# A change to a kernel

A Trainium2 kernel in Tile for eight cores. Each change is traced through the code before it is run; then its result is given, and at the end why.

## The inputs

From the reference program:

~~~python
kernel_name = 'mk_xattn_seq_d1_seqx_r4_2646a0'
~~~

The reference program's inputs, by name, type and shape, before any split over the cores:

~~~text
x: bfloat16 [2, 1024, 256]
ctx_1024: bfloat16 [2, 77, 256]
L0_xattn_sa_wq: bfloat16 [256, 256]
L0_xattn_sa_bq: bfloat16 [256]
L0_xattn_sa_wk: bfloat16 [256, 256]
L0_xattn_sa_bk: bfloat16 [256]
L0_xattn_sa_wv: bfloat16 [256, 256]
L0_xattn_sa_bv: bfloat16 [256]
L0_xattn_sa_wo: bfloat16 [256, 256]
L0_xattn_sa_bo: bfloat16 [256]
L0_xattn_ca_wq: bfloat16 [256, 256]
L0_xattn_ca_bq: bfloat16 [256]
L0_xattn_ca_wk: bfloat16 [256, 256]
L0_xattn_ca_bk: bfloat16 [256]
L0_xattn_ca_wv: bfloat16 [256, 256]
L0_xattn_ca_bv: bfloat16 [256]
L0_xattn_ca_wo: bfloat16 [256, 256]
L0_xattn_ca_bo: bfloat16 [256]
L0_xattn_ln1_g: bfloat16 [256]
L0_xattn_ln1_b: bfloat16 [256]
L0_xattn_ln2_g: bfloat16 [256]
L0_xattn_ln2_b: bfloat16 [256]
L0_xattn_ln3_g: bfloat16 [256]
L0_xattn_ln3_b: bfloat16 [256]
L0_xattn_router_w: bfloat16 [256, 8]
L0_xattn_router_b: bfloat16 [8]
L0_xattn_e_w1: bfloat16 [8, 256, 1024]
L0_xattn_e_b1: bfloat16 [8, 1024]
L0_xattn_e_w2: bfloat16 [8, 1024, 256]
L0_xattn_e_b2: bfloat16 [8, 256]
~~~

## The kernel

This version passes the check below. Lines that stand in the diff are not repeated here, as marked.

~~~python
import numpy as np
import ml_dtypes
import concourse.bass as bass
import concourse.tile as tile
from concourse import mybir
BF = mybir.dt.bfloat16
F32 = mybir.dt.float32
U32 = mybir.dt.uint32
AF = mybir.ActivationFunctionType
ALU = mybir.AluOpType
D, H, HD, FF, E = 256, 16, 16, 1024, 8
SK = 77
CAP = 64
NEG = -1.0e30
def input_shard_spec():
    return {
        "x": ("core_a", None, None),
        "ctx_1024": ("core_a", None, None),
    }
def _tables():
    p = np.arange(128)
    cols = {}
    cols["i32"] = (p[:, None] == np.arange(32)[None, :]).astype(np.float32)
    cols["tri"] = (p[:, None] < p[None, :]).astype(np.float32) + 128.0 * np.eye(128)
    cols["iota"] = np.tile(128 + np.arange(CAP)[None, :], (128, 1))
    ind = np.zeros((128, 8, CAP))
    for f in range(8):
        ind[f, f, :] = 1.0
    cols["ind"] = ind.reshape(128, 8 * CAP)
    cols["mask8"] = np.where(p[:, None] // 16 == np.arange(8)[None, :], 0.25, 0.0)
    off, parts, o = {}, [], 0
    for k, v in cols.items():
        off[k] = (o, o + v.shape[1])
        o += v.shape[1]
        parts.append(v)
    tab = np.concatenate(parts, axis=1).astype(ml_dtypes.bfloat16)
    k = np.arange(128)
    msk = np.stack(
        [
            np.where((p[:, None] < 32) & (k[None, :] > 4 * p[:, None] + r), NEG, 0.0)
            for r in range(4)
        ]
    ).astype(ml_dtypes.bfloat16)
    return tab, off, msk, np.eye(128).astype(ml_dtypes.bfloat16)
def kernel(tc, ins, outs):
    nc = tc.nc
    I = {k.replace("L0_xattn_", ""): v[tuple(slice(None) for _ in v.shape)] for k, v in ins.items()}
    out = outs[0][:, :, :]
    tab_np, off, msk_np, id_np = _tables()
# ... lines 50 to 67 stand in the diff
        r_pe = nc.tensor.partition_id() % 4
# ... lines 69 to 82 stand in the diff
            i = CN.index(name)
            with nc.allow_non_contiguous_dma(reason="small bias columns"):
                eng.dma_start(out=cols[:, 2 * i : 2 * i + 2], in_=I[name].rearrange("(k p) -> p k", p=128))
# ... lines 86 to 157 stand in the diff
        wu = pbig()
        for i in range(6):
            nc.tensor.matmul(wu[:, i % 2, :], zer[:, 0:128], zer[:], start=True, stop=True)
        xT = S([128, 2, 1024], name="xT")
# ... lines 162 to 232 stand in the diff
            on = S([128, H, HD], name="on" + nm)
# ... lines 234 to 258 stand in the diff
            mv, rstd = ln_stats(y[:], nm)
            z = S([128, D], name="z" + nm)
# ... lines 261 to 272 stand in the diff
            xn = S([128, D], name="xn" + nm)
            nc.gpsimd.tensor_tensor(xn[:], xg[:], b, ALU.add)
            return xn
        def cross(t, zT):
            nm = f"c{t}"
            q2 = S([128, 2, 128], name="q2" + nm)
            ps = psm([128, 2, 128])
            for m in range(2):
                for k in range(2):
# ... lines 282 to 287 stand in the diff
                for a in range(8):
                    nc.tensor.matmul(Sp[0:SK, a // 4, (a % 4) * 128 : (a % 4 + 1) * 128], K2[:, m, a, :], q2[:, m, :], start=True, stop=True)
# ... lines 290 to 300 stand in the diff
            for k in range(2):
                nc.tensor.matmul(ps[:], zT[:, k, :], F["rw"][:, k, :], start=(k == 0), stop=(k == 1))
            lg = S([128, E], F32, name="lg" + nm)
            nc.vector.tensor_tensor(lg[:], ps[:], F["rb"][:], ALU.add)
            mx = S([128, E], F32, name="mx" + nm)
# ... lines 306 to 311 stand in the diff
            for h in range(2):
# ... lines 313 to 318 stand in the diff
                cs = slice(256 * h, 256 * h + 256)
                for k in range(2):
# ... lines 321 to 330 stand in the diff
            nc.vector.tensor_scalar(den[:], th[:], -1.0, 1.0, ALU.mult, ALU.add)
            rd = S([128, E], F32, name="rd" + nm)
# ... lines 333 to 390 stand in the diff
                cc.remote_dma_broadcast_einops(ev[:], yo[:], remote_sem=recv, repeat="R p f -> S p R f")
# ... lines 392 to 464 stand in the diff
~~~

## The check

Each version is built for the chip and then run in the instruction-level simulator with its race detector on. The run must end, and the outputs must be finite and agree with the reference within bounds. A version can fail by a data race, a semaphore race, a deadlock, NaN or inf, wrong values, a read of memory that it has not written, or a refusal by the build. The simulator fills memory that was never written with NaN and refuses most reads of bytes that still belong to an earlier tile. Tile gives a tile its slot at its first write; tiles of one tag take their slots in the order in which the code first writes them, while other ready work may be reordered; a deadlock over slots is found when the kernel is built.

## Change 1, to the kernel above

~~~diff
--- before.py
+++ after.py
@@ -50,18 +50,21 @@
     tab_d = nc.inline_tensor(tab_np, name="ctab")
     msk_d = nc.inline_tensor(msk_np, name="cmask")
     id_d = nc.inline_tensor(id_np, name="cident")
+    ET = mybir.EngineType
     psS_cm = tc.psum_pool(name="psS", bufs=2)
     with (
         tc.sbuf_pool(name="sb", bufs=1) as sb,
         tc.psum_pool(name="psC", bufs=1) as psC,
+        tc.manual_schedule(engines={ET.PE, ET.Activation, ET.DVE, ET.Pool, ET.SP}),
     ):
         psS = psS_cm.__enter__()
-        def S(shape, dt=BF, name=None):
-            return sb.tile(shape, dt, name=name, tag=name)
+        st, F, W, R = {}, {}, {}, {}
+        def S(shape, dt=BF, name=None, bufs=None):
+            return sb.tile(shape, dt, name=name, tag=name, bufs=bufs)
         def pbig(dt=F32, shape=(128, 2, 512)):
             return psS.tile(list(shape), dt, name="big", tag="big")
-        def pcb():
-            return psC.tile([128, 2, 512], F32, name="cb", tag="cb")
+        def pcb(dt=F32, shape=(128, 2, 512)):
+            return psC.tile(list(shape), dt, name="cb", tag="cb")
         def psm(shape, dt=F32):
             return psC.tile(shape, dt, name="sm", tag="sm")
         r_act = nc.scalar.partition_id() % 4
@@ -69,14 +72,14 @@
         x = I["x"][0]
         x_sb = S([128, 8, D], name="x_sb")
         xv = x.rearrange("(j p) d -> p j d", p=128)
+        identt = S([128, 128], name="ident")
+        ident = identt[:]
         nc.sync.dma_start(out=x_sb[:, 0:4, :], in_=xv[:, 0:4, :])
-        identt = S([128, 128], name="ident")
         nc.scalar.dma_start(out=identt[:], in_=id_d[:, :])
-        ident = identt[:]
         def loadw(eng, name):
             t = S([128, 2, D], name=name)
             eng.dma_start(out=t[:], in_=I[name].rearrange("(k p) n -> p k n", p=128))
-            return t
+            W[name] = t
         cols = S([128, 16], name="cols")
         CN = ["sa_bq", "sa_bk", "ca_bq", "ca_bk", "ln1_g", "ln1_b", "ln2_g", "ln2_b"]
         def loadcol(eng, name):
@@ -86,72 +89,74 @@
         def loadrow(eng, name, n=D):
             t = S([128, n], name=name + "_r")
             eng.dma_start(out=t[:], in_=I[name].unsqueeze(0).broadcast_to([128, n]))
-            return t
-        W, R = {}, {}
-        W["sa_wk"] = loadw(nc.sync, "sa_wk")
-        W["sa_wq"] = loadw(nc.scalar, "sa_wq")
+            R[name] = t
+        loadw(nc.scalar, "sa_wq")
+        loadw(nc.sync, "sa_wk")
+        loadcol(nc.gpsimd, "sa_bq")
         loadcol(nc.gpsimd, "sa_bk")
-        loadcol(nc.gpsimd, "sa_bq")
         tab = S([128, tab_np.shape[1]], name="tab")
-        nc.sync.dma_start(out=tab[:], in_=tab_d[:, :])
         def T(k):
             return tab[:, off[k][0] : off[k][1]]
+        zer = S([128, 512], name="zer")
+        nc.vector.memset(zer[:], 0.0)
+        dum = S([128, 1], F32, name="dum")
+        nc.scalar.activation(dum[:], zer[:, 0:1], AF.Exp)
+        nc.sync.dma_start(out=tab[:], in_=tab_d[:, :])
         mskt = S([128, 128], name="mskt")
         nc.scalar.dma_start(out=mskt[:], in_=msk_d[bass.ds(r_act, 1)][0])
-        W["sa_wv"] = loadw(nc.sync, "sa_wv")
-        R["sa_bv"] = loadrow(nc.gpsimd, "sa_bv")
         nc.sync.dma_start(out=x_sb[:, 4:8, :], in_=xv[:, 4:8, :])
+        loadw(nc.sync, "sa_wv")
+        loadrow(nc.gpsimd, "sa_bv")
         xq = S([128, 2, D], name="xq")
         xqv = x.rearrange("(t p r) d -> r p t d", r=4, t=2)
         nc.scalar.dma_start(out=xq[:], in_=xqv[bass.ds(r_act, 1)][0])
-        W["sa_wo"] = loadw(nc.sync, "sa_wo")
+        loadw(nc.sync, "sa_wo")
         ctx_sb = S([SK, D], name="ctx_sb")
         nc.sync.dma_start(out=ctx_sb[:], in_=I["ctx_1024"][0])
         for n in ["ca_wk", "ca_wv", "ca_wq", "ca_wo"]:
-            W[n] = loadw(nc.sync, n)
-        R["sa_bo"] = loadrow(nc.gpsimd, "sa_bo")
+            loadw(nc.sync, n)
+        V = S([128, 8, H, 17], name="V")
+        V2 = S([SK, H, 17], name="V2")
+        mhalf = S([128, 1], F32, name="mhalf")
+        nc.gpsimd.memset(mhalf[:], -0.5)
+        nc.gpsimd.memset(V[:, :, :, 16:17], 1.0)
+        nc.gpsimd.memset(V2[:, :, 16:17], 1.0)
+        loadrow(nc.gpsimd, "sa_bo")
         for n in ["ca_bk", "ca_bq", "ln1_g", "ln1_b", "ln2_g", "ln2_b"]:
             loadcol(nc.gpsimd, n)
         for n in ["ca_bv", "ln1_g", "ln1_b", "ca_bo", "ln2_g", "ln2_b", "ln3_g", "ln3_b"]:
-            R[n] = loadrow(nc.gpsimd, n)
+            loadrow(nc.gpsimd, n)
         rw = S([128, 2, E], name="rw")
         nc.sync.dma_start(out=rw[:], in_=I["router_w"].rearrange("(k p) n -> p k n", p=128))
-        R["router_b"] = loadrow(nc.sync, "router_b", E)
+        loadrow(nc.sync, "router_b", E)
+        b1s = S([64, 128], name="b1s")
+        nc.sync.dma_start(out=b1s[:], in_=I["e_b1"].rearrange("e (f p) -> (e f) p", p=128))
         w1, w2 = [], []
         for c in range(4):
             a = S([128, 2, 2, FF], name=f"w1_{c}")
             nc.sync.dma_start(out=a[:], in_=I["e_w1"][2 * c : 2 * c + 2].rearrange("e (k p) f -> p e k f", p=128))
             w1.append(a)
-        b1t = S([128, E, 128], name="b1t")
-        nc.vector.memset(b1t[:], 0.0)
-        nc.sync.dma_start(out=b1t[0:8, :, :], in_=I["e_b1"].rearrange("e (f p) -> f e p", p=128))
+        b2t = S([128, 4, D], name="b2t")
+        b2v = I["e_b2"].rearrange("(c h) d -> h c d", h=2)
+        for hh in range(2):
+            nc.sync.dma_start(out=b2t[64 * hh : 64 * hh + 64], in_=b2v[hh].unsqueeze(0).broadcast_to([64, 4, D]))
         for c in range(4):
             b = S([128, 2, 8, D], name=f"w2_{c}")
             nc.sync.dma_start(out=b[:], in_=I["e_w2"][2 * c : 2 * c + 2].rearrange("e (f p) d -> p e f d", p=128))
             w2.append(b)
-        b2t = S([128, 4, D], name="b2t")
-        b2v = I["e_b2"].rearrange("(c h) d -> h c d", h=2)
-        for hh in range(2):
-            nc.sync.dma_start(out=b2t[64 * hh : 64 * hh + 64], in_=b2v[hh].unsqueeze(0).broadcast_to([64, 4, D]))
-        zer = S([128, 512], name="zer")
-        nc.vector.memset(zer[:], 0.0)
-        mhalf = S([128, 1], F32, name="mhalf")
-        nc.gpsimd.memset(mhalf[:], -0.5)
-        V = S([128, 8, H, 17], name="V")
-        nc.gpsimd.memset(V[:, :, :, 16:17], 1.0)
-        V2 = S([SK, H, 17], name="V2")
-        nc.gpsimd.memset(V2[:, :, 16:17], 1.0)
         Pd = {}
-        for d in range(4):
+        for d in range(2):
             for m in range(2):
                 P = S([128, 8, 128], name=f"P{d}_{m}")
                 if d > 0:
-                    nc.gpsimd.memset(P[:, :, 0 : 32 * d], 0.0)
+                    nc.vector.memset(P[:, :, 0 : 32 * d], 0.0)
                 Pd[d, m] = P
+        for d in range(2, 4):
+            P = S([128, 16, 128], name=f"P{d}")
+            nc.vector.memset(P[:, :, 0 : 32 * d], 0.0)
+            Pd[d] = P
         colf = S([128, 16], F32, name="colf")
         mask8 = S([128, 8], F32, name="mask8")
-        nc.vector.tensor_copy(colf[:, 0:4], cols[:, 0:4])
-        nc.vector.tensor_copy(mask8[:], T("mask8"))
         def C(name, k):
             i = 2 * CN.index(name) + k
             return colf[:, i : i + 1]
@@ -162,71 +167,103 @@
         KT = S([128, 2, 1024], name="KT")
         QZ = S([128, 2, 2, 8, 128], name="QZ")
         Qs = S([128, 2, 2, 128], name="Qs")
-        bvb = R["sa_bv"][:].rearrange("p (h e) -> p h e", h=H)
-        def keys_half(hh):
-            ps = pbig(BF, (128, 2, 1024))
+        def x_transpose(hh, ps):
             for k in range(2):
                 for j in range(4):
                     nc.tensor.transpose(ps[:, k, j * 128 : (j + 1) * 128], x_sb[:, 4 * hh + j, k * 128 : (k + 1) * 128], ident)
+                sl = slice(hh * 512, hh * 512 + 512)
+                if k == 0 or hh == 1:
+                    nc.vector.tensor_copy(xT[:, k, sl], ps[:, k, 0:512])
+                else:
+                    nc.scalar.copy(xT[:, k, sl], ps[:, k, 0:512])
+        def key_mm(hh, m, pk):
             sl = slice(hh * 512, hh * 512 + 512)
-            nc.vector.tensor_copy(xT[:, 0, sl], ps[:, 0, 0:512])
-            nc.scalar.copy(xT[:, 1, sl], ps[:, 1, 0:512])
-            pk = pbig()
+            for k in range(2):
+                nc.tensor.matmul(pk[:, m, :], W["sa_wk"][:, k, m * 128 : (m + 1) * 128], xT[:, k, sl], start=(k == 0), stop=(k == 1))
+        def key_ev(hh, m, pk):
+            sl = slice(hh * 512, hh * 512 + 512)
+            if hh == 0:
+                nc.scalar.activation(KT[:, m, sl], pk[:, m, :], AF.Identity, bias=C("sa_bk", m))
+            else:
+                nc.vector.tensor_scalar(KT[:, m, sl], pk[:, m, :], C("sa_bk", m), None, ALU.add)
+        def query_mm(t):
+            ps = psm([128, 2, 128])
             for m in range(2):
                 for k in range(2):
-                    nc.tensor.matmul(pk[:, m, :], W["sa_wk"][:, k, m * 128 : (m + 1) * 128], xT[:, k, sl], start=(k == 0), stop=(k == 1))
-            for m in range(2):
-                nc.scalar.activation(KT[:, m, sl], pk[:, m, :], AF.Identity, bias=C("sa_bk", m))
-        def queries(t):
-            xTr = [xT[:, k, t * 512 : (t + 1) * 512].rearrange("p (q r) -> p r q", r=4)[:, bass.ds(r_pe, 1), :] for k in range(2)]
-            for m in range(2):
-                ps = psm([128, 1, 128])
-                for k in range(2):
-                    nc.tensor.matmul(ps[:], W["sa_wq"][:, k, m * 128 : (m + 1) * 128], xTr[k], start=(k == 0), stop=(k == 1))
-                nc.vector.tensor_scalar(Qs[:, m, t, :], ps[:, 0, :], C("sa_bq", m), None, ALU.add)
-                for a in range(8):
-                    nc.vector.tensor_scalar(QZ[:, m, t, a, :], Qs[:, m, t, :], mask8[:, a : a + 1], None, ALU.mult)
+                    xTr = xT[:, k, t * 512 : (t + 1) * 512].rearrange("p (q r) -> p r q", r=4)[:, bass.ds(r_pe, 1), :]
+                    nc.tensor.matmul(ps[:, m : m + 1, :], W["sa_wq"][:, k, m * 128 : (m + 1) * 128], xTr, start=(k == 0), stop=(k == 1))
+            return ps
+        def query_ev(t, m, ps):
+            nc.vector.tensor_scalar(Qs[:, m, t, :], ps[:, m, :], C("sa_bq", m), None, ALU.add)
+        def query_mask(t, m, eng):
+            for a in range(8):
+                if eng is nc.gpsimd:
+                    eng.tensor_scalar(QZ[:, m, t, a, :], Qs[:, m, t, :], mask8[:, a : a + 1], 1.0, ALU.mult, ALU.mult)
+                else:
+                    eng.tensor_scalar(QZ[:, m, t, a, :], Qs[:, m, t, :], mask8[:, a : a + 1], None, ALU.mult)
         def values(kb2):
             ps = pcb()
             for u in range(2):
                 kb = kb2 * 2 + u
                 for k in range(2):
                     nc.tensor.matmul(ps[:, u, 0:256], xT[:, k, kb * 128 : (kb + 1) * 128], W["sa_wv"][:, k, :], start=(k == 0), stop=(k == 1))
+            bvb = R["sa_bv"][:].rearrange("p (h e) -> p h e", h=H)
             for u in range(2):
                 nc.vector.tensor_tensor(V[:, kb2 * 2 + u, :, 0:16], ps[:, u, 0:256].rearrange("p (h e) -> p h e", h=H), bvb, ALU.add)
-        keys_half(0)
-        queries(0)
-        values(0)
-        values(1)
-        def attn(t, part):
-            if part == 0:
-                acc = psS.tile([128, H, 17], F32, name="acc", tag="acc", bufs=1)
-                nc.tensor.matmul(acc[:], zer[:, 0:128], zer[:, 0:272].rearrange("p (h e) -> p h e", h=H), start=True, stop=False, skip_group_check=True)
-                st["acc", t] = acc
-                kbs = range(0, 4)
-            else:
-                acc = st["acc", t]
-                kbs = range(4, 8)
+        def attn(t):
+            acc = psS.tile([128, H, 17], F32, name="acc", tag="acc", bufs=1)
+            st["acc", t] = acc
             nkb = 4 * t + 4
-            for kb in kbs:
+            groups = []
+            for kb in range(0, nkb):
                 d = kb - 4 * t
+                if d < 2:
+                    groups += [(kb, d, (0,)), (kb, d, (1,))]
+                else:
+                    groups.append((kb, d, (0, 1)))
+            if t == 1:
+                groups = [g for g in groups if g[0] < 4 and g[2] == (0,)] + [g for g in groups if g[0] < 4 and g[2] == (1,)] + groups[8:]
+            def scores(g):
+                kb, d, ms = g
                 n = 128 if d < 0 else 128 - 32 * d
-                for m in range(2):
-                    Sp = pbig()
+                Sp = pbig()
+                i32 = T("i32").unsqueeze(1)
+                if len(ms) == 1:
+                    m = ms[0]
                     for b in range(2):
                         o = Sp[:, b, 0 : 4 * n].rearrange("p (a q) -> p a q", a=4)
                         nc.tensor.matmul(o, KT[:, m, kb * 128 : (kb + 1) * 128], QZ[:, m, t, 4 * b : 4 * b + 4, 128 - n :], start=True, stop=(d < 0))
                         if d >= 0:
-                            i32 = T("i32").unsqueeze(1).broadcast_to([128, 4, 32])
-                            nc.tensor.matmul(o[:, :, 0:32], mskt[:], i32, start=False, stop=True)
+                            nc.tensor.matmul(o[:, :, 0:32], mskt[:], i32.broadcast_to([128, 4, 32]), start=False, stop=True)
+                    src = Sp[:, :, 0 : 4 * n].rearrange("p b (a q) -> p b a q", q=n)
                     P = Pd[d, m] if d >= 0 else S([128, 8, 128], name=f"Pf{kb % 2}_{m}")
-                    nc.scalar.activation(
-                        P[:, :, 128 - n :].rearrange("p (b a) q -> p b a q", b=2),
-                        Sp[:, :, 0 : 4 * n].rearrange("p b (a q) -> p b a q", q=n),
-                        AF.Exp,
-                    )
+                    dst = P[:, :, 128 - n :].rearrange("p (b a) q -> p b a q", b=2)
+                else:
+                    for m in ms:
+                        o = Sp[:, m, 0 : 8 * n].rearrange("p (a q) -> p a q", a=8)
+                        nc.tensor.matmul(o, KT[:, m, kb * 128 : (kb + 1) * 128], QZ[:, m, t, :, 128 - n :], start=True, stop=False)
+                        nc.tensor.matmul(o[:, :, 0:32], mskt[:], i32.broadcast_to([128, 8, 32]), start=False, stop=True)
+                    src = Sp[:, :, 0 : 8 * n].rearrange("p b (a q) -> p b a q", q=n)
+                    P = Pd[d]
+                    dst = P[:, :, 128 - n :].rearrange("p (b a) q -> p b a q", b=2)
+                nc.scalar.activation(dst, src, AF.Exp)
+                return P
+            def pv(g, P):
+                kb, d, ms = g
+                for i, m in enumerate(ms):
                     for a in range(8):
-                        nc.tensor.matmul(acc[:, m * 8 + a, :], P[:, a, :], V[:, kb, m * 8 + a, :], start=False, stop=(kb == nkb - 1), skip_group_check=True)
+                        nc.tensor.matmul(acc[:, m * 8 + a, :], P[:, i * 8 + a, :], V[:, kb, m * 8 + a, :], start=False, stop=(kb == nkb - 1), skip_group_check=True)
+            def cost(g):
+                n = 128 if g[1] < 0 else 128 - 32 * g[1]
+                return (8 * len(g[2]) * n + 61) / 1200.0 + 0.01
+            Ps = [scores(groups[0]), scores(groups[1])]
+            nc.tensor.matmul(acc[:], zer[:, 0:128], zer[:, 0:272].rearrange("p (h e) -> p h e", h=H), start=True, stop=False, skip_group_check=True)
+            yield cost(groups[0]) + 0.3
+            for i, g in enumerate(groups):
+                if i + 2 < len(groups):
+                    Ps.append(scores(groups[i + 2]))
+                pv(g, Ps[i])
+                yield cost(groups[min(i + 1, len(groups) - 1)])
         def norm_proj(acc, wo, res, nm):
             rs = S([128, H], F32, name="rs" + nm)
             nc.vector.reciprocal(rs[:], acc[:, :, 16])
@@ -234,25 +271,27 @@
             for k in range(2):
                 hs = slice(8 * k, 8 * k + 8)
                 nc.vector.tensor_tensor(on[:, hs, :], acc[:, hs, 0:16], rs[:, hs].unsqueeze(2).broadcast_to([128, 8, HD]), ALU.mult)
+            yield 0.9
             ps = psm([128, 2, 128], BF)
             onf = on[:].rearrange("p h e -> p (h e)")
             for k in range(2):
                 nc.tensor.transpose(ps[:, k, :], onf[:, k * 128 : (k + 1) * 128], ident)
             oT = S([128, 2, 128], name="oT" + nm)
             nc.vector.tensor_copy(oT[:], ps[:])
+            yield 0.7
             pw = psm([128, D])
             nc.tensor.matmul(pw[:], ident, res, start=True, stop=False)
             for k in range(2):
                 nc.tensor.matmul(pw[:], oT[:, k, :], wo[:, k, :], start=False, stop=(k == 1))
-            return pw
+            st["pw"] = pw
         def ln_stats(y, nm):
-            st = S([128, 6], F32, name="st" + nm)
-            nc.vector.bn_stats(st[:], y)
+            s6 = S([128, 6], F32, name="st" + nm)
+            nc.vector.bn_stats(s6[:], y)
             mv = S([128, 2], F32, name="mv" + nm)
-            nc.vector.bn_aggr(mv[:], st[:])
+            nc.vector.bn_aggr(mv[:], s6[:])
+            rstd = S([128, 1], F32, name="rstd" + nm)
             ve = S([128, 1], F32, name="ve" + nm)
             nc.vector.tensor_scalar(ve[:], mv[:, 1:2], 1e-5, None, ALU.add)
-            rstd = S([128, 1], F32, name="rstd" + nm)
             nc.gpsimd.tensor_tensor(rstd[:], ve[:], mhalf[:], ALU.pow)
             return mv, rstd
         def ln_z(y, nm):
@@ -261,12 +300,13 @@
             for k in range(2):
                 ks = slice(k * 128, k * 128 + 128)
                 nc.vector.tensor_scalar(z[:, ks], y[:, ks], mv[:, 0:1], rstd[:], ALU.subtract, ALU.mult)
+            yield 2.9
             ps = psm([128, 2, 128], BF)
             for k in range(2):
                 nc.tensor.transpose(ps[:, k, :], z[:, k * 128 : (k + 1) * 128], ident)
             zT = S([128, 2, 128], name="zT" + nm)
             nc.vector.tensor_copy(zT[:], ps[:])
-            return z, zT
+            st["z"] = (z, zT)
         def affine(z, g, b, nm):
             xg = S([128, D], F32, name="xg" + nm)
             nc.gpsimd.tensor_tensor(xg[:], z[:], R[g][:], ALU.mult)
@@ -282,6 +322,7 @@
                     nc.tensor.matmul(ps[:, m, :], F["wq"][:, k, m * 128 : (m + 1) * 128], zT[:, k, :], start=(k == 0), stop=(k == 1))
             for m in range(2):
                 nc.vector.tensor_scalar(q2[:, m, :], ps[:, m, :], F["bq"][:, m : m + 1], None, ALU.add)
+            yield 1.0
             P2 = []
             for m in range(2):
                 Sp = pcb()
@@ -290,11 +331,12 @@
                 P = S([SK, 8, 128], name=f"P2{t}_{m}")
                 nc.scalar.activation(P[:].rearrange("p (b a) q -> p b (a q)", b=2), Sp[0:SK], AF.Exp)
                 P2.append(P)
+                yield 1.7
             acc = psm([128, H, 17])
             for m in range(2):
                 for a in range(8):
                     nc.tensor.matmul(acc[:, m * 8 + a, :], P2[m][:, a, :], V2[:, m * 8 + a, :], start=True, stop=True)
-            return acc
+            st["acc2"] = acc
         def route(t, z, zT, x2):
             nm = f"r{t}"
             ps = psm([128, E])
@@ -306,6 +348,7 @@
             nc.vector.max(mx[:], lg[:])
             M = S([128, E], name="M" + nm)
             nc.vector.tensor_scalar(M[:], lg[:], mx[:, 1:2], None, ALU.is_ge)
+            yield 0.9
             pp = psm([128, E])
             nc.tensor.matmul(pp[:], T("tri"), M[:], start=True, stop=True)
             Sel = S([128, E, CAP], name="Sel" + nm)
@@ -313,6 +356,8 @@
                 es = slice(4 * h, 4 * h + 4)
                 nc.vector.tensor_tensor(Sel[:, es], T("iota").unsqueeze(1).broadcast_to([128, 4, CAP]), pp[:, es].unsqueeze(2).broadcast_to([128, 4, CAP]), ALU.is_equal)
             Xg = S([128, 2, E, CAP], name="Xg" + nm)
+            st["Xg", t] = Xg
+            yield 0.7
             pb = pcb()
             for h in range(2):
                 es = slice(4 * h, 4 * h + 4)
@@ -321,10 +366,13 @@
                     nc.tensor.matmul(pb[:, k, cs], z[:, k * 128 : (k + 1) * 128], Sel[:, es].rearrange("p e s -> p (e s)"), start=True, stop=True)
                 nc.vector.tensor_scalar(Xg[:, 0, es].rearrange("p e s -> p (e s)"), pb[:, 0, cs], C("ln2_g", 0), C("ln2_b", 0), ALU.mult, ALU.add)
                 nc.scalar.activation(Xg[:, 1, es].rearrange("p e s -> p (e s)"), pb[:, 1, cs], AF.Identity, bias=C("ln2_b", 1), scale=C("ln2_g", 1))
+            st["routed", t] = True
+            yield 0.6
             dm = S([128, E], F32, name="dm" + nm)
             nc.vector.tensor_scalar(dm[:], mx[:], mx[:, 0:1], None, ALU.subtract)
             th = S([128, E], F32, name="th" + nm)
             nc.scalar.activation(th[:], dm[:], AF.Tanh, scale=0.5)
+            yield 0.4
             num = S([128, E], F32, name="num" + nm)
             nc.vector.tensor_scalar(num[:], th[:], 1.0, None, ALU.add)
             den = S([128, E], F32, name="den" + nm)
@@ -333,58 +381,102 @@
             nc.vector.reciprocal(rd[:], den[:])
             ex = S([128, E], F32, name="ex" + nm)
             nc.vector.tensor_tensor(ex[:], num[:], rd[:], ALU.mult)
+            yield 0.4
             sm = S([128, 1], F32, name="sm" + nm)
             nc.vector.reduce_sum(sm[:], ex[:], axis=mybir.AxisListType.X)
             rsm = S([128, 1], F32, name="rsm" + nm)
             nc.vector.reciprocal(rsm[:], sm[:])
+            yield 0.3
             dd = S([128, 1], F32, name="dd" + nm)
             nc.vector.tensor_scalar(dd[:], ex[:, 1:2], ex[:, 0:1], rsm[:], ALU.subtract, ALU.mult)
             tt = S([128, 1], F32, name="tt" + nm)
             nc.scalar.activation(tt[:], dd[:], AF.Tanh, scale=-0.5)
-            wts = S([128, 2], F32, name="wts" + nm)
-            nc.vector.tensor_scalar(wts[:, 0:1], tt[:], 0.5, 0.5, ALU.mult, ALU.add)
-            nc.vector.tensor_scalar(wts[:, 1:2], tt[:], -0.5, 0.5, ALU.mult, ALU.add)
+            yield 0.5
+            w2nd = S([128, 1], F32, name="wts" + nm)
+            nc.vector.tensor_scalar(w2nd[:], tt[:], -0.5, 0.5, ALU.mult, ALU.add)
             f1 = S([128, E], F32, name="f1" + nm)
             nc.vector.tensor_scalar(f1[:], lg[:], mx[:, 0:1], tt[:], ALU.is_ge, ALU.mult)
             f2 = S([128, E], F32, name="f2" + nm)
-            nc.vector.scalar_tensor_tensor(f2[:], M[:], wts[:, 1:2], f1[:], ALU.mult, ALU.add)
+            nc.vector.scalar_tensor_tensor(f2[:], M[:], w2nd[:], f1[:], ALU.mult, ALU.add)
             SW = S([128, E, CAP], name="SW" + nm)
             nc.gpsimd.tensor_tensor(SW[:], Sel[:], f2[:].unsqueeze(2).broadcast_to([128, E, CAP]), ALU.mult)
+            yield 2.2
             pt = psm([128, 4, 128], BF)
             swf = SW[:].rearrange("p e s -> p (e s)")
             for c in range(4):
                 nc.tensor.transpose(pt[:, c, :], swf[:, c * 128 : (c + 1) * 128], ident)
             SWT = S([128, 4, 128], name="SWT" + nm)
             nc.vector.tensor_copy(SWT[:], pt[:])
-            return Xg, SWT
-        def moe(t, Xg, SWT, x2):
+            st["SWT", t] = SWT
+        def chain(t):
+            yield from norm_proj(st["acc", t], W["sa_wo"], xr[:, t, :], f"a{t}")
+            yield from ln_z(st["pw"], f"l1{t}")
+            z1, z1T = st["z"]
+            xr2 = affine(z1, "ln1_g", F["lb"][:], f"l1{t}")
+            yield 0.4
+            yield from cross(t, z1T)
+            st["crossed", t] = True
+            yield 0.5
+            yield from norm_proj(st["acc2"], W["ca_wo"], xr2[:], f"b{t}")
+            yield from ln_z(st["pw"], f"l2{t}")
+            z2, z2T = st["z"]
+            x2 = affine(z2, "ln2_g", R["ln2_b"][:], f"l2{t}")
+            st["x2", t] = x2
+            yield 0.4
+            yield from route(t, z2, z2T, x2)
+        def moe(t):
             nm = f"m{t}"
-            py = psE.tile([128, D], F32, name="py", tag="py", bufs=1)
-            nc.tensor.matmul(py[:], ident, x2[:], start=True, stop=False, skip_group_check=True)
-            for c in range(4):
-                hT = S([128, 2, 8, CAP], name=f"hT_{c}")
-                for u in range(2):
-                    e = 2 * c + u
-                    ph = psE.tile([128, 8, CAP], F32, name="ph", tag="ph", bufs=3)
-                    nc.tensor.matmul(ph[:].rearrange("p f s -> p (f s)"), b1t[:, e, :], T("ind"), start=True, stop=False, skip_group_check=True)
-                    for f in range(8):
-                        for k in range(2):
-                            nc.tensor.matmul(ph[:, f, :], w1[c][:, u, k, f * 128 : (f + 1) * 128], Xg[:, k, e, :], start=False, stop=(k == 1), skip_group_check=True)
-                    nc.scalar.activation(hT[:, u], ph[:], AF.Gelu)
+            hT = {}
+            def up(e):
+                c, u = divmod(e, 2)
+                if u == 0:
+                    hT[c] = S([128, 2, 8, CAP], name=f"hT_{c}")
+                ph = psE.tile([128, 8, CAP], F32, name="ph", tag="ph", bufs=3)
+                for f in range(8):
+                    for k in range(2):
+                        nc.tensor.matmul(ph[:, f, :], w1[c][:, u, k, f * 128 : (f + 1) * 128], Xg[:, k, e, :], start=(k == 0), stop=(k == 1))
+                hb = S([128, 8, CAP], F32, name="hb", bufs=3)
+                nc.vector.tensor_tensor(hb[:], ph[:], F["b1"][:, e * 8 : e * 8 + 8].unsqueeze(2).broadcast_to([128, 8, CAP]), ALU.add)
+                nc.scalar.activation(hT[c][:, u], hb[:], AF.Gelu)
+            def down(c):
                 pe = psE.tile([128, D], F32, name="pe", tag="pe", bufs=1)
                 for f in range(8):
                     for u in range(2):
-                        nc.tensor.matmul(pe[64 * u : 64 * u + 64, :], hT[:, u, f, :], w2[c][:, u, f, :], start=(f == 0), stop=(f == 7), skip_group_check=True)
+                        nc.tensor.matmul(pe[64 * u : 64 * u + 64, :], hT[c][:, u, f, :], w2[c][:, u, f, :], start=(f == 0), stop=(f == 7), skip_group_check=True)
                 eo = S([128, D], name=f"eo_{c}")
                 nc.vector.tensor_tensor(eo[:], pe[:], b2t[:, c, :], ALU.add)
-                nc.tensor.matmul(py[:], SWT[:, c, :], eo[:], start=False, stop=(c == 3), skip_group_check=True)
+                return eo
+            def scatter(c, eo):
+                nc.tensor.matmul(st["py", t][:], st["SWT", t][:, c, :], eo[:], start=False, stop=(c == 3), skip_group_check=True)
+            Xg = st["Xg", t]
+            dt = 0.62
+            for e in range(4):
+                up(e)
+                yield dt
+            py = psE.tile([128, D], F32, name="py", tag="py", bufs=1)
+            st["py", t] = py
+            nc.tensor.matmul(py[:], ident, st["x2", t][:], start=True, stop=False, skip_group_check=True)
+            prev = None
+            for c in range(4):
+                eo = down(c)
+                yield 1.2
+                for e in (2 * c + 4, 2 * c + 5):
+                    if e < 8:
+                        up(e)
+                        yield dt
+                if prev is not None:
+                    scatter(*prev)
+                prev = (c, eo)
+            yield 0.3
+            scatter(*prev)
             mv, rstd = ln_stats(py[:], nm)
             t1 = S([128, D], F32, name="t1" + nm)
             nc.vector.scalar_tensor_tensor(t1[:], py[:], mv[:, 0:1], R["ln3_g"][:], ALU.subtract, ALU.mult)
             yo = S([128, D], name="yo" + nm)
             nc.vector.scalar_tensor_tensor(yo[:], t1[:], rstd[:], R["ln3_b"][:], ALU.mult, ALU.add)
-            return yo
-        def gather(t, yo):
+            st["yo", t] = yo
+        def gather(t):
+            yo = st["yo", t]
             ev = S([128, 8, D], name=f"every{t}")
             with tc.collective(replica_groups=[list(range(8))], shared_outs=[ev[:]], sems=1) as cc:
                 (recv,) = cc.sems
@@ -392,73 +484,123 @@
                 cc.wait_inc(recv, 16, acquire=[ev[:]])
             ov = out.rearrange("b (t p r) d -> t p b (r d)", t=2, r=4)[t]
             nc.sync.dma_start(out=ov, in_=ev[:].rearrange("p (b r) d -> p b (r d)", b=2))
-        st = {}
-        F = {}
-        attn(0, 0)
-        keys_half(1)
-        queries(1)
-        values(2)
-        values(3)
-        nc.vector.tensor_copy(colf[:, 4:16], cols[:, 4:16])
         xr = S([128, 2, D], name="xr")
-        for t in range(2):
-            nc.gpsimd.tensor_tensor(xr[:, t, :], xq[:, t, :], R["sa_bo"][:], ALU.add)
-        F["lb"] = S([128, D], F32, name="lb")
-        nc.gpsimd.tensor_tensor(F["lb"][:], R["ln1_b"][:], R["ca_bo"][:], ALU.add)
         ctxT = S([128, 2, SK], name="ctxT")
-        ps = psm([128, 2, 128], BF)
-        for k in range(2):
-            nc.tensor.transpose(ps[:, k, 0:SK], ctx_sb[:, k * 128 : (k + 1) * 128], ident[0:SK, 0:SK])
-        nc.vector.tensor_copy(ctxT[:], ps[:, :, 0:SK])
         K2s = S([128, 2, SK], name="K2s")
         K2 = S([128, 2, 8, SK], name="K2")
-        ps = psm([128, 2, SK])
+        def second_half():
+            values(0)
+            yield 0.8
+            values(1)
+            yield 0.8
+            x_transpose(1, pcb(BF, (128, 2, 1024)))
+            yield 0.9
+            pq = query_mm(1)
+            pk = pcb()
+            key_mm(1, 0, pk)
+            query_ev(1, 0, pq)
+            query_ev(1, 1, pq)
+            query_mask(1, 0, nc.vector)
+            query_mask(1, 1, nc.gpsimd)
+            yield 1.2
+            key_mm(1, 1, pk)
+            for m in range(2):
+                key_ev(1, m, pk)
+            yield 1.6
+            values(2)
+            yield 0.9
+            values(3)
+            yield 0.9
+            nc.vector.tensor_copy(colf[:, 4:16], cols[:, 4:16])
+            for t in range(2):
+                nc.gpsimd.tensor_tensor(xr[:, t, :], xq[:, t, :], R["sa_bo"][:], ALU.add)
+            F["lb"] = S([128, D], F32, name="lb")
+            ps = pcb(BF, (128, 2, 1024))
+            for k in range(2):
+                nc.tensor.transpose(ps[:, k, 0:SK], ctx_sb[:, k * 128 : (k + 1) * 128], ident[0:SK, 0:SK])
+            nc.vector.tensor_copy(ctxT[:], ps[:, :, 0:SK])
+            yield 0.8
+            ps = pcb()
+            for m in range(2):
+                for k in range(2):
+                    nc.tensor.matmul(ps[:, m, 0:SK], W["ca_wk"][:, k, m * 128 : (m + 1) * 128], ctxT[:, k, :], start=(k == 0), stop=(k == 1))
+            for m in range(2):
+                nc.vector.tensor_scalar(K2s[:, m, :], ps[:, m, 0:SK], C("ca_bk", m), None, ALU.add)
+            for m in range(2):
+                for a in range(8):
+                    nc.gpsimd.tensor_scalar(K2[:, m, a, :], K2s[:, m, :], mask8[:, a : a + 1], 1.0, ALU.mult, ALU.mult)
+            nc.gpsimd.tensor_tensor(F["lb"][:], R["ln1_b"][:], R["ca_bo"][:], ALU.add)
+            yield 0.8
+            ps = pcb()
+            for k in range(2):
+                nc.tensor.matmul(ps[0:SK, 0, 0:D], ctxT[:, k, :], W["ca_wv"][:, k, :], start=(k == 0), stop=(k == 1))
+            nc.vector.tensor_tensor(V2[:, :, 0:16], ps[0:SK, 0, 0:D].rearrange("p (h e) -> p h e", h=H), R["ca_bv"][0:SK, :].rearrange("p (h e) -> p h e", h=H), ALU.add)
+            F["wq"] = S([128, 2, D], name="wqf")
+            F["rw"] = S([128, 2, E], name="rwf")
+            F["bq"] = S([128, 2], F32, name="bqf")
+            F["rb"] = S([128, E], F32, name="rbf")
+            for k in range(2):
+                nc.vector.tensor_scalar(F["wq"][:, k, :], W["ca_wq"][:, k, :], C("ln1_g", k), None, ALU.mult)
+                nc.vector.tensor_scalar(F["rw"][:, k, :], rw[:, k, :], C("ln2_g", k), None, ALU.mult)
+            yield 0.8
+            ps = pcb()
+            cb_ = 2 * CN.index("ln1_b")
+            for m in range(2):
+                for k in range(2):
+                    nc.tensor.matmul(ps[:, 0, m : m + 1], W["ca_wq"][:, k, m * 128 : (m + 1) * 128], cols[:, cb_ + k : cb_ + k + 1], start=(k == 0), stop=(k == 1))
+            nc.vector.tensor_tensor(F["bq"][:], ps[:, 0, 0:2], colf[:, 4:6], ALU.add)
+            cb_ = 2 * CN.index("ln2_b")
+            for k in range(2):
+                nc.tensor.matmul(ps[:, 1, 0:E], cols[:, cb_ + k : cb_ + k + 1].broadcast_to([128, 128]), rw[:, k, :], start=(k == 0), stop=(k == 1))
+            nc.vector.tensor_tensor(F["rb"][:], ps[:, 1, 0:E], R["router_b"][:], ALU.add)
+            yield 0.8
+            ps = pcb(BF, (128, 2, 1024))
+            nc.tensor.transpose(ps[:, 0, 0:64], b1s[:], ident[0:64, 0:64])
+            F["b1"] = S([128, 64], F32, name="b1c")
+            nc.vector.tensor_copy(F["b1"][:], ps[:, 0, 0:64])
+        def run(streams, until=None):
+            while streams and not (until and until()):
+                s = min(streams, key=lambda v: v[0])
+                try:
+                    s[0] += next(s[1])
+                except StopIteration:
+                    streams.remove(s)
+                    st["end", id(s[1])] = s[0]
+                    st["now"] = s[0]
+            return streams
+        ps = pbig(BF, (128, 2, 1024))
+        x_transpose(0, ps)
+        pk = pbig()
+        nc.vector.tensor_copy(colf[:, 0:4], cols[:, 0:4])
+        pq = query_mm(0)
+        query_ev(0, 0, pq)
+        query_ev(0, 1, pq)
+        nc.vector.tensor_copy(mask8[:], T("mask8"))
         for m in range(2):
-            for k in range(2):
-                nc.tensor.matmul(ps[:, m, :], W["ca_wk"][:, k, m * 128 : (m + 1) * 128], ctxT[:, k, :], start=(k == 0), stop=(k == 1))
-        for m in range(2):
-            nc.vector.tensor_scalar(K2s[:, m, :], ps[:, m, :], C("ca_bk", m), None, ALU.add)
-        for m in range(2):
-            for a in range(8):
-                nc.gpsimd.tensor_scalar(K2[:, m, a, :], K2s[:, m, :], mask8[:, a : a + 1], 1.0, ALU.mult, ALU.mult)
-        ps = psm([SK, D])
-        for k in range(2):
-            nc.tensor.matmul(ps[:], ctxT[:, k, :], W["ca_wv"][:, k, :], start=(k == 0), stop=(k == 1))
-        nc.vector.tensor_tensor(V2[:, :, 0:16], ps[:].rearrange("p (h e) -> p h e", h=H), R["ca_bv"][0:SK, :].rearrange("p (h e) -> p h e", h=H), ALU.add)
-        F["wq"] = S([128, 2, D], name="wqf")
-        F["rw"] = S([128, 2, E], name="rwf")
-        F["bq"] = S([128, 2], F32, name="bqf")
-        F["rb"] = S([128, E], F32, name="rbf")
-        for k in range(2):
-            nc.vector.tensor_scalar(F["wq"][:, k, :], W["ca_wq"][:, k, :], C("ln1_g", k), None, ALU.mult)
-            nc.vector.tensor_scalar(F["rw"][:, k, :], rw[:, k, :], C("ln2_g", k), None, ALU.mult)
-        ps = psm([128, 2, 4])
-        cb_ = 2 * CN.index("ln1_b")
-        for m in range(2):
-            for k in range(2):
-                nc.tensor.matmul(ps[:, m, 0:1], W["ca_wq"][:, k, m * 128 : (m + 1) * 128], cols[:, cb_ + k : cb_ + k + 1], start=(k == 0), stop=(k == 1))
-        nc.vector.tensor_tensor(F["bq"][:], ps[:, :, 0], colf[:, 4:6], ALU.add)
-        ps = psm([128, E])
-        cb_ = 2 * CN.index("ln2_b")
-        for k in range(2):
-            nc.tensor.matmul(ps[:], cols[:, cb_ + k : cb_ + k + 1].broadcast_to([128, 128]), rw[:, k, :], start=(k == 0), stop=(k == 1))
-        nc.vector.tensor_tensor(F["rb"][:], ps[:], R["router_b"][:], ALU.add)
-        def chain(t):
-            pw = norm_proj(st["acc", t], W["sa_wo"], xr[:, t, :], f"a{t}")
-            z1, z1T = ln_z(pw, f"l1{t}")
-            xr2 = affine(z1, "ln1_g", F["lb"][:], f"l1{t}")
-            acc2 = cross(t, z1T)
-            pw = norm_proj(acc2, W["ca_wo"], xr2[:], f"b{t}")
-            z2, z2T = ln_z(pw, f"l2{t}")
-            x2 = affine(z2, "ln2_g", R["ln2_b"][:], f"l2{t}")
-            Xg, SWT = route(t, z2, z2T, x2)
-            st["moe", t] = (Xg, SWT, x2)
-        chain(0)
-        attn(1, 0)
-        attn(1, 1)
-        chain(1)
+            key_mm(0, m, pk)
+            key_ev(0, m, pk)
+            query_mask(0, m, nc.vector)
+        a0 = attn(0)
+        sh = [0.5, second_half()]
+        ss = [[0.0, a0], sh]
+        run(ss, lambda: not any(v[1] is a0 for v in ss))
+        now = st["now"]
+        a1 = attn(1)
+        c0 = [now, chain(0)]
+        ss = [v for v in ss] + [[now, a1], c0]
+        run(ss, lambda: not any(v[1] is a1 for v in ss))
+        now = st["now"]
         psS_cm.__exit__(None, None, None)
         with tc.psum_pool(name="psE", bufs=1, reuse_waits="tile") as psE:
-            for t in range(2):
-                yo = moe(t, *st["moe", t])
-                gather(t, yo)
+            c1 = [now, chain(1)]
+            ss.append(c1)
+            run(ss, lambda: ("routed", 0) in st and ("crossed", 1) in st)
+            m0 = [c1[0], moe(0)]
+            ss.append(m0)
+            run(ss, lambda: ("yo", 0) in st)
+            gather(0)
+            run(ss, lambda: ("routed", 1) in st)
+            m1 = [c1[0], moe(1)]
+            ss.append(m1)
+            run(ss)
+            gather(1)
~~~

### Trace

1. The hunks, in order.
 - Setup: `manual_schedule` over five engines; dicts `st, F, W, R` move up; `S` gains `bufs`; `pcb` gains dtype and shape.
 - Loads: `loadw`/`loadrow` store into `W`/`R`; DMAs and memsets are reordered; `b1s` [64,128] replaces `b1t`; dummy Exp into `dum`; `P2`, `P3` become [128,16,128].
 - Keys, queries, values: split into `x_transpose`, `key_mm`, `key_ev`, `query_*`; `values` uses tag `cb`.
 - `attn` becomes a generator with scores two groups ahead; tags `big`, `acc`, `Pf*`.
 - `norm_proj`, `ln_z`, `cross`, `route`, `chain`, `moe` become generators with `yield` costs, passing tiles through `st`; tags `sm`, `cb`.
 - `moe`: bias through `hb` (bufs 3) and `F["b1"]` instead of a matmul with `b1t`.
 - Tail: `second_half()` holds the rest of the preparation, including the writes of `xr` and `F[...]`; `run` interleaves the streams by least time.

2. Space. `big` takes 2 x 2 banks, `acc` 1, `cb` 2 and `sm` 1, which is 8 banks. After `psS` closes, `ph` 3 + `py` 1 + `pe` 1 = 5, the number `psS` held. The bf16 `cb` form (2 x 1024 x 2 B = 4 KiB) is again two banks. In SBUF `hb` adds 3 x 2 KiB and `b1t` gives back 2 KiB; growth is small. No refusal here.

3. Startup. `zer` is memset before `dum`'s Exp reads it. `cols[:, 0:4]` is filled by `loadcol` of `sa_bq` and `sa_bk` before `colf[:, 0:4]`; `mask8` is copied from `tab` before `query_mask(0, m, nc.vector)`. `KT` half 0 and `QZ[..., 0, ...]` are emitted before `attn(0)` begins.

4. `attn(0)`. Groups: (kb0,m0), (kb0,m1), (kb1,m0), (kb1,m1), (kb2,both), (kb3,both). For d=2, n=64, so `Sp[:, m, 0:512]` is exactly one bank; for d=3 it is 256 columns. Each bank gets a `start=True` matmul over the whole range and then the mask matmul with `start=False`: one accumulation group per bank. Exp empties `Sp` in the same step, so two `big` slots suffice. The columns of P below 32d are memset. This closes.

5. Since the streams emit instructions in an order set by `run`, a producer in one stream may be emitted after its consumer in another. The times decide it, and all are constants. With `cost` = (8·len·n+61)/1200 + 0.01: d=0 gives 0.914, d=1 0.701, d=2 0.914, d=3 0.4875. For `a0`: 1.214 (first yield, with +0.3), then 0.914, 0.701, 0.701, 0.914, 0.4875, 0.4875. It ends at 5.419, which becomes `now`.

6. `second_half` starts at 0.5. Its steps fall at: `values(0)` 0.5; `values(1)` 1.3; `x_transpose(1, ...)` 2.1; `query_mm(1)` and masks 3.0; `key_mm(1, 1, pk)` with `key_ev` 4.2; `values(2)` 5.8; `values(3)` 6.7; `colf[:, 4:16]`, `xr`, `ctxT` 7.6; K2 and the write of `F["lb"]` 8.4; V2, `F["wq"]`, `F["rw"]` 9.2; `F["bq"]`, `F["rb"]` 10.0; `F["b1"]` 10.8.

7. Does `attn(0)` read V early? `pv` of group 0 (kb 0) comes at 1.214, after `values(0)` at 0.5. kb 2 comes at 4.444, after `values(1)` at 1.3. `attn(1)` starts at 5.419: `QZ[:, :, 1]` came at 3.0 and KT's second half at 4.2. V for kb 4 came at 5.8, well before its use. These reads close.

8. Can `acc` deadlock? At 5.419 the list is `[sh, a1, c0]` with `sh` at 5.8, so `a1` goes first. Its zero matmul into the new `acc` waits for the DVE reads of the old one in `norm_proj`, which `c0` emits next. Those need only earlier PE work, and no DVE instruction needing later PE work is emitted between. No cycle. Likewise `Pf0_0` for kb 2 waits on ACT for `pv` of kb 0, which on PE follows the kb 2 scores and needs no later Exp. No cycle.

9. `chain(0)` starts at 5.419. Its first step reads `acc` and does `yield 0.9`; at 6.319 come the transposes and `oT`, then `yield 0.7`; at 7.019 comes
 `nc.tensor.matmul(pw[:], ident, res, start=True, stop=False)`
 where `res` is `xr[:, t, :]` with t=0. Who has written `xr` by then? The only writer is
 `nc.gpsimd.tensor_tensor(xr[:, t, :], xq[:, t, :], R["sa_bo"][:], ALU.add)`
 inside `second_half`, in the step at 7.6.

10. Check of the interleaving, pick by pick: a1 5.419 → 6.633; c0 5.419 → 6.319; sh 5.8 → 6.7 (`values(2)`); c0 6.319 → 7.019; a1 6.633 → 7.547; sh 6.7 → 7.6 (`values(3)`). Now a1 is at 7.547, c0 at 7.019 and sh at 7.6, and `min` takes c0. The `pw` matmul reading `xr[:, 0, :]` is therefore emitted before any write to `xr`. `xr = S([128, 2, D], name="xr")` only names the tile, and a slot comes at the first write. Dependencies follow code order, so nothing makes PE wait for the GpSimd add; that add would at most be ordered after the read. The before-version emitted the `xr` adds ahead of `chain(0)`; that order is lost here. The margin is 0.58 in `run`'s units, and no runtime timing enters it.

11. Remaining consumers of `second_half`. After 7.019, `ln_z` yields 2.9, so `affine` reads `F["lb"]` at 9.919, after its write at 8.4. `cross` at 10.319 reads `F["wq"]` (9.2) and `F["bq"]` (10.0); its first `cb` comes at 11.319, after the last `cb` of `second_half` at 10.8. K2 and V2 precede. The V2 add covers columns 0:16, and the ones in column 16 were memset. These hold; `xr` is the exception.

12. Does the single `sm` slot stay live across a yield? `acc2` does, across the `yield 0.5` after `cross`. For t=0 that is 14.719 to 15.219, when only `a1`, which uses no `sm`, is alive. For t=1 it is 27.45 to 27.95, after `c0` took its last `sm` tile `pt` at 26.119. Other `sm` tiles are read before the next yield. No deadlock.

13. `moe`: `hb` adds `F["b1"]`, a [128,64] transpose of `b1s` whose column e·8+f matches `e * 8 : e * 8 + 8`. `ph` now uses one `start=True` per f region; the Trainium skill says a start clears the bits of the whole bank, but each f finishes both k before the next f starts, so finished sums stay. `py` is one group, opened before its scatters. Nothing fails.

14. Weighing. The single fault found is step 10: the residual operand `xr[:, 0, :]` is read by TensorE before its only producer is emitted, on every build, because `run` uses constants. NaN would be its consequence if the read were let through, but the read of unwritten memory is met first. The forecast is a failure by a read of never-written memory.

Verdict before the run: it reads memory that it has not written, or goes out of bounds (chance of passing: 4 in 100).

### Result

The version read memory that it had not written, or went out of bounds.

~~~text
concourse.bass_interp.WorkerFailure: Worker process crashed during simulation: 1 (exit code 1), 2 (exit code 1), 3 (exit code 1), 4 (exit code 1), 5 (exit code 1), 6 (exit code 1), 7 (exit code 1), 8 (exit code 1)
Worker 1 raised RuntimeError: Attempt to read data for sbuf tensor xr_225 (id: 60) accessed memory that's uninitialized
(The other workers' errors are in this exception's `raised`, and on stderr.)
~~~

## Trying a fix

Step 10 found this fault. The tensor `xr_225` is its `xr`: `chain(0)` emits the residual matmul at 7.019, while the only adds that write `xr` wait for the 7.6 step of `second_half`. A repair can emit both adds before 7.019; the `values(2)` step at 5.8 does so.

~~~diff
--- before.py
+++ after.py
@@ -508,4 +508,6 @@
                 key_ev(1, m, pk)
             yield 1.6
+            for t in range(2):
+                nc.gpsimd.tensor_tensor(xr[:, t, :], xq[:, t, :], R["sa_bo"][:], ALU.add)
             values(2)
             yield 0.9
@@ -513,6 +515,4 @@
             yield 0.9
             nc.vector.tensor_copy(colf[:, 4:16], cols[:, 4:16])
-            for t in range(2):
-                nc.gpsimd.tensor_tensor(xr[:, t, :], xq[:, t, :], R["sa_bo"][:], ALU.add)
             F["lb"] = S([128, D], F32, name="lb")
             ps = pcb(BF, (128, 2, 1024))
~~~

The adds now come at 5.8, after the loads of `xq` and `sa_bo` and before the matmul at 7.019, so TensorE waits for them. No `yield` changes, so the other recounted orders stand, and no space is added. On Pool they precede the first `rstd` and need only those loads, so no cycle arises. What remains is a second fault hidden behind the first, such as reading `acc` after `psS` closes; the build accepted that. Chance of passing: 85 in 100.

The patched version passed the check.

The run confirms that issuing both adds in the 5.8 step is enough, and that no second fault lay behind the first in the simulator; the patched version was not run on a chip. The patch cures the fault: the matmul now has an earlier write to wait for. It gives up no part of the change, but the first `rstd` now stands behind the adds on Pool. The order still rests on `yield` constants, with 1.219 to spare; issuing the adds before `run` first starts would remove that.

## Why change 1 failed

Tile takes dependencies from the order in which the code issues accesses, and a `yield` cost is no dependency. A read issued before the tile's first write therefore gets no wait on it. Before the change straight-line code protected these lines: both adds stood ahead of the call `chain(0)`. The message names the tensor, not the reader; the residual matmul is its first reader.

A chip would be harmed too: the code leaves the matmul unordered behind the GpSimd add, so whatever bytes SBUF holds can enter the residual (not run).

The trace in hindsight. The forecast was right, with the right cause. Steps 9 and 10 decided it: they replayed the pick order and found the reader issued ahead of the writer.

The times of `a0` and of `second_half`, recounted, agree with the code, and so do the read and the write of `F["lb"]` in step 11.

The failing run bears out the doubt of step 10, that a matmul issued before the add gets no wait on it. It stopped at `xr` in the simulator and so settled nothing on the later stages beyond what the build had accepted; the patched version ran through those of steps 11 to 13 unchanged and passed.

To carry over. When straight-line code is split into generators interleaved by constant costs, replay the picks by hand and check that each tile's writer is issued before its first reader; estimated time creates no dependency.
